# A change to a kernel

A Trainium2 kernel in raw Bass. Each change is traced through the code before it is run; then its result is given, and at the end why.

## The inputs

From the reference program:

~~~python
kernel_name = 'mk_xattn_ffn_d1_seqx_r2_876ec2'
~~~

The reference program's inputs, by name, type and shape:

~~~text
x: float32 [4, 1024, 512]
ctx_1024: float32 [4, 2048, 512]
mask_BxS_bf1: bool [4, 1024]
L0_xattn_W_q: float32 [512, 512]
L0_xattn_W_k: float32 [512, 512]
L0_xattn_W_v: float32 [512, 512]
L0_xattn_W_o: float32 [512, 512]
L0_ffn_rhs: float32 [512, 512]
~~~

## The kernel

This version passes the check below. Parts that the changes do not touch are left out, as marked.

~~~python
import math
from contextlib import ExitStack
import concourse.bass as bass
from concourse import mybir
F32, F32R, BF16, U8, I32 = mybir.dt.float32, mybir.dt.float32r, mybir.dt.bfloat16, mybir.dt.uint8, mybir.dt.int32
ALU, ACT, AX = mybir.AluOpType, mybir.ActivationFunctionType, mybir.AxisListType
B, SQ, SK, D, H = 4, 1024, 2048, 512, 16
DH = D // H
G = 4
P = 128
KC = D // P
QB = 512
KT = SK // P
STEPS = 2 * KT
LAG = 2
RING = 4
CTX_HALF = 256
ROWS = 256
EPS = 1e-5
ROUND = 1.5 * 2 ** 23
CLIP = 50.0
SAFE_NORMS = 0.96 * CLIP * CLIP * DH
CREDIT = 1
THIRDS = 3
BOTH = {
    0: [("load_xr", 0), ("O", 0, 0)], 1: [("O", 0, 1)], 2: [("load_raw", 1), ("O", 0, 2)],
    3: [("K", 0, 0)], 4: [("K", 0, 1)], 5: [("K", 0, 2)], 6: [("K", 0, 3)],
    7: [("quant", 0), ("N", 0, "k"), ("V", 0, 0, 0)], 8: [("V", 0, 0, 1), ("stats", 0)], 9: [("whole", 0), ("V", 0, 0, 2), ("apply", 0)],
    10: [("T", 0), ("V", 0, 1, 0)], 11: [("V", 0, 1, 1)], 12: [("V", 0, 1, 2), ("X", 0)],
    13: [("split", 1), ("load_x", 1), ("F", 0), ("O", 1, 0)], 14: [("load_xr", 1), ("O", 1, 1)],
    15: [("load_raw", 2), ("O", 1, 2), ("stats", 1)],
    16: [("K", 1, 0), ("apply", 1)], 17: [("K", 1, 1)], 18: [("K", 1, 2), ("X", 1)], 19: [("load_x", 2), ("K", 1, 3)],
    20: [("N", 1, "k"), ("Q", 0)], 21: [("Q", 1)], 22: [("Q", 2)], 23: [("Q", 3), ("quant", 1)],
    24: [("N", 2, "q"), ("V", 1, 0, 0)], 25: [("whole", 1), ("V", 1, 0, 1)], 26: [("V", 1, 0, 2), ("bound",)],
    27: [("next_orows",), ("T", 1), ("V", 1, 1, 0)], 28: [("V", 1, 1, 1)], 29: [("V", 1, 1, 2), ("flag",)],
    30: [("F", 1), ("split", 2)],
}
ALONE = {
    0: [("load_raw", 1), ("load_x", 1), ("K", 0, 0)], 1: [("load_raw", 2), ("K", 0, 1)],
    2: [("K", 0, 2), ("stats", 0)], 3: [("K", 0, 3), ("apply", 0)],
    4: [("X", 0), ("stats", 1), ("apply", 1), ("V", 0, 0, 0)], 5: [("X", 1), ("N", 0, "k"), ("split", 1), ("V", 0, 1, 0)],
    6: [("load_x", 2), ("Q", 0)], 7: [("Q", 1)], 8: [("Q", 2)], 9: [("Q", 3)],
    10: [("K", 1, 0)], 11: [("N", 2, "q"), ("K", 1, 1)], 12: [("K", 1, 2)], 13: [("K", 1, 3)],
    14: [("split", 2), ("V", 1, 0, 0)], 15: [("N", 1, "k"), ("bound",), ("V", 1, 1, 0), ("flag",)],
}
for at, done in tuple(ALONE.items()):
    ALONE[at] = [q for p in done for q in ([p[:-1] + (third,) for third in range(THIRDS)] if p[0] == "V" else [p])]
PIECES = "KVXQOTFN"
SOON = "KQN"
STAGE_C = ("O", "T", "F", "next_orows", "load_xr", "quant", "whole")
DIRECT = (3, 8)
class Segment:
    def __init__(self, a, b, c, prev, more, batches, parts, direct=(), last_a=False):
        self.a, self.b, self.c = a, b, c
        self.prev = prev
        self.last_a = last_a
        self.more = more
        self.batches, self.parts = batches, parts
        self.n = (batches[1] - batches[0]) * (parts[1] - parts[0])
        self.plan = BOTH if b else ALONE
        assert all(kt < KT - RING for kt in direct)
        self.direct = direct
        self.added = [kt for kt in range(KT) if kt not in direct]
        self.adds = len(self.added) - 1
    def at(self, slot):
        return [p for p in self.plan.get(slot, []) if (self.c if p[0] in STAGE_C else self.a)]
    def pieces(self, slot):
        return [p for p in self.at(slot) if p[0] in PIECES]
    def tiles(self):
        out = []
        for slot in range(STEPS):
            for p in self.pieces(slot):
                if p[0] not in "VO" or p[-1] == 0:
                    out.append(p[:-1] if p[0] in "VO" else p)
        return out
    def nth(self, *tile):
        return self.tiles().index(tile) + 1
    def adds_to(self, kt):
        return max(self.added.index(kt), 1) if kt in self.added else None
SEGMENTS = [
    Segment(1, 0, 0, 0, 0, (-1, 0), (0, 3)),
    Segment(1, 0, 0, 0, 0, (-1, 0), (3, 4)),
    Segment(1, 1, 0, 0, 1, (0, 1), (0, 1)),
    Segment(1, 1, 0, 1, 1, (0, 1), (1, 4)),
    Segment(1, 1, 1, 1, 1, (1, 2), (0, 4)),
    Segment(1, 1, 1, 1, 1, (2, 3), (0, 3)),
    Segment(1, 1, 1, 1, 1, (2, 3), (3, 4), last_a=True),
# ... lines 88 to 92 left out
FIRST_B, FIRST_C = (min(s for s, g in enumerate(SEGMENTS) if on(g)) for on in (lambda g: g.b, lambda g: g.c))
for before, segment in zip(SEGMENTS, SEGMENTS[1:]):
    segment.direct_before = before.direct
    assert segment.n == 1 or not segment.prev or segment.direct == before.direct
STAGED = 12
COUNTS = {
# ... lines 99 to 101 left out
    "q_loaded0": (0, 64, 0), "q_loaded1": (0, 64, 0),
    **{f"{part}_stored{n}": (lambda seg, n=n: 0 if not seg.a else 16 * STAGED // 4 if not seg.b else 16 * STAGED // 2 if n < 2 else 0)
       for part in ("hi", "lo") for n in range(4)},
    "v_stored": (64, 0, 0), "o_stored": (0, 64, 0), "y_stored": (0, 0, 32),
# ... lines 106 to 119 left out
class Counter:
    def __init__(self, sems, s, it):
        self.sems, self.it, self.s = sems, it, s
        self.seg = SEGMENTS[s] if s < len(SEGMENTS) else None
    def per(self, name, seg):
        if callable(COUNTS[name]):
            return COUNTS[name](seg)
        a, b, c = COUNTS[name]
        return a * seg.a + b * seg.b + c * seg.c
    def wait_alone(self, eng, name, k):
        self.wait(eng, name, k)
        eng.sem_inc(self.sems["waits_alone"], 1)
    def wait(self, eng, name, k):
        base = CREDIT + sum(self.per(name, g) * g.n for g in SEGMENTS[:self.s]) + k
        if self.seg is None or self.seg.n == 1:
            if base >= 1:
                eng.wait_ge(self.sems[name], base)
            return
        per = self.per(name, self.seg)
        assert base >= 1, (name, k, self.s)
        eng.wait_ge(self.sems[name], self.it * per + base if per else base)
def program(nc, x, ctxT, mask, wqT, wkT, wvT, woT, rhsT, out):
    es = ExitStack()
    with es:
        def sb(name, shape, dt=F32):
            return es.enter_context(nc.sbuf_tensor(name, shape, dt))
        def pb(name, shape, dt=F32):
            return es.enter_context(nc.psum_tensor(name, shape, dt))
        def sem(name):
            return es.enter_context(nc.semaphore(name))
        k_parts = nc.dram_tensor("k_parts", (B * G, 2, P, SK), F32).ap()
        q_parts = nc.dram_tensor("q_parts", (B * G, 2, P, SQ), F32).ap()
        v_parts = nc.dram_tensor("v_parts", (B * G, P, KT, P), F32).ap()
        o_parts = nc.dram_tensor("o_parts", (B * G, 2, P, SQ), F32).ap()
        recip_row = nc.dram_tensor("recip_row", (G, QB), F32).ap()
# ... lines 155 to 211 left out
        def stage_of(seg, n):
            hi, lo, bufs = (stage_hi, stage_lo, 2) if seg.b else (stages_alone[:, 0], stages_alone[:, 1], 4)
            return hi[:, n % bufs, :], lo[:, n % bufs, :], n % bufs, n // bufs
        def squares_of(seg, n):
            at = v_stage[:, :] if seg.b else alone[:, 3 * D:4 * D] if n == 0 else probs[:, 0, n, :]
            return at.bitcast(BF16).rearrange("p (m t) -> p m t", m=KC)
        class Buffers:
            def __init__(self, seg, t):
                self.raw, self.hi, self.lo, self.x_in = raw, ctx_hi, ctx_lo, x_in[:, :]
                if not seg.b:
                    if t == 1:
                        self.raw = alone[:, 0:KC * CTX_HALF].rearrange("p (k t) -> p k t", k=KC)
                        self.hi, self.lo = split_alone[:, 0], split_alone[:, 1]
                        self.x_in = alone[:, 2 * D:3 * D]
# ... lines 226 to 238 left out
        NCONST = 6
        def runs(eng, body, between):
            for s, seg in enumerate(SEGMENTS):
                if s in (FIRST_B, FIRST_C):
                    between(Counter(sems, s, 0))
                if seg.n == 1:
                    body(seg, Counter(sems, s, 0), 0)
                else:
                    with eng.Fori(0, seg.n) as it:
                        body(seg, Counter(sems, s, it), it)
        TAIL = SQ // P
# ... lines 250 to 262 left out
        def load_rows(sp, c):
            for part in range(2):
                sp.dma_start(t_rows[c % 2][part][:, :, :].bitcast(F32),
                             o_parts[(B - 1) * G:B * G, part, :, c * ROWS:(c + 1) * ROWS].rearrange("g p t -> p g t")) \
                    .then_inc(ts[f"rows_loaded{c}"], 16)
        def load_residuals(sp, ct, half):
            if half == 0:
                ct.wait_alone(sp, "step_summed", -LAG)
                ct.wait_alone(sp, "add_done", -1)
            sp.dma_start(t_x[:, half * 4:half * 4 + 4, :], x[first_tile + half * 4:first_tile + half * 4 + 4, :, :].rearrange("t p d -> p t d")) \
                .then_inc(ts[f"x_loaded{half}"], 16)
        def last_rows_sync(sp):
            t_start.wait_alone(sp, "o_stored", 0)
            for c in range(G // 2, G):
                sp.wait_ge(ts["o_full"], 2 * (c - 1))
                load_rows(sp, c)
            for t in range(TAIL):
                sp.wait_ge(ts["y_added"], t + 1)
                sp.dma_start(out[first_tile + t, :, :], t_n[:, t, :]).then_inc(ts["y_stored"], 16)
            sp.wait_ge(ts["y_stored"], 16 * TAIL)
            t_start.wait_alone(sp, "y_stored", 0)
        def last_rows_tensor(pe, three_passes):
            t_start.wait(pe, "exp_done", 0)
            def project(t):
                if t % 2 == 0:
                    pe.wait_ge(ts[f"rows_loaded{t // 2}"], 32)
                if t >= 4:
                    pe.wait_ge(ts["x1_done"], t - 3)
                hi, lo = t_rows[t // 2 % 2]
                rows = slice(t % 2 * P, (t % 2 + 1) * P)
                three_passes(scores[:, t % 4, :], (lambda kc: hi[:, kc, rows], lambda kc: lo[:, kc, rows]),
                             (lambda kc: w_hi["o"][:, kc, :], lambda kc: w_lo["o"][:, kc, :]), None).then_inc(ts["o_full"], 1)
            def transpose(t):
                pe.wait_ge(ts["q8_ready"], t + 1)
                if t >= 2:
                    pe.wait_ge(ts["qT_copied"], t - 1)
                for kc in range(KC):
                    last = nc.tensor.transpose(tile[:, t % 2, 0:QB // 2].bitcast(BF16)[:, kc * P:(kc + 1) * P],
                                               t_q8[:, t, kc * P:(kc + 1) * P], ident_bf[:, :])
                last.then_inc(ts["t_full"], 1)
            def feed_forward(t):
                pe.wait_ge(ts["qT_copied"], t + 1)
                if t >= 2:
                    pe.wait_ge(ts["y_scaled"], t - 1)
                elif t == 0:
                    t_start.wait(pe, "sums_copied", 0)
                for kc in range(KC):
                    last = nc.tensor.matmul((wsum, dsum)[t % 2][:, :], t_qT[:, t, kc, :], rhs_q[:, kc, :],
                                            start=(kc == 0), stop=(kc == KC - 1))
                last.then_inc(ts["f_full"], 1)
# ... lines 313 to 319 left out
            def apply(t):
                act.wait_ge(ts["shifted"], t + 1)
                nc.scalar.activation(t_n[:, t, :], t_x[:, t, :], ACT.Identity, bias=t_var[:, t:t + 1], scale=t_rstd[:, t:t + 1]) \
                    .then_inc(ts["applied"], 1)
            def whole(t):
                act.wait_ge(ts["rounded"], t + 1)
                nc.scalar.activation(t_q8[:, t, :], t_n[:, t, :], ACT.Copy, bias=-ROUND).then_inc(ts["q8_ready"], 1)
            def copy(t):
                act.wait_ge(ts["t_full"], t + 1)
                nc.scalar.copy(t_qT[:, t, :, :], tile[:, t % 2, 0:QB // 2].bitcast(BF16).rearrange("p (k t) -> p k t", k=KC)) \
                    .then_inc(ts["qT_copied"], 1)
# ... lines 331 to 336 left out
            def link(ins):
                nonlocal chain
                chain += 1
                ins.then_inc(ts["chain"], 1)
                dve.wait_ge(ts["chain"], chain)
            def residual(t):
                dve.wait_ge(ts[f"x_loaded{t // 4}"], 16)
                dve.wait_ge(ts["o_full"], t + 1)
                nc.vector.scalar_tensor_tensor(t_x[:, t, :], scores[:, t % 4, :], mask_f[:, first_tile + t:first_tile + t + 1],
                                               t_x[:, t, :], ALU.mult, ALU.add).then_inc(ts["x1_done"], 1)
                dve.wait_ge(ts["x1_done"], t + 1)
                link(nc.vector.bn_stats(t_stats[:, t, :], t_x[:, t, :]))
                link(nc.vector.bn_aggr(t_mean_var[:, t, :], t_stats[:, t, :]))
                nc.vector.tensor_scalar(t_var[:, t:t + 1], t_mean_var[:, t, 1:2], EPS, None, ALU.add).then_inc(ts["var_ready"], 1)
            def shift(t):
                dve.wait_ge(ts["rstd_ready"], t + 1)
                nc.vector.tensor_scalar(t_var[:, t:t + 1], t_rstd[:, t:t + 1], t_mean_var[:, t, 0:1], -1.0, ALU.mult, ALU.mult) \
                    .then_inc(ts["shifted"], 1)
            def quantise(t):
                dve.wait_ge(ts["applied"], t + 1)
                link(nc.vector.tensor_reduce(t_amax[:, t:t + 1], t_n[:, t, :], AX.X, ALU.max, apply_absolute_value=True))
                link(nc.vector.tensor_scalar(t_scale[:, t:t + 1], t_amax[:, t:t + 1], 1e-12, 1.0 / 127.0, ALU.max, ALU.mult))
                link(nc.vector.reciprocal(t_inv[:, t:t + 1], t_scale[:, t:t + 1]))
                nc.vector.tensor_scalar(t_n[:, t, :], t_n[:, t, :], t_inv[:, t:t + 1], ROUND, ALU.mult, ALU.add).then_inc(ts["rounded"], 1)
            def scale(t):
                dve.wait_ge(ts["f_full"], t + 1)
                nc.vector.scalar_tensor_tensor(t_n[:, t, :], (wsum, dsum)[t % 2][:, :], t_scale[:, t:t + 1], rhs_scale[:, :],
                                               ALU.mult, ALU.mult).then_inc(ts["y_scaled"], 1)
# ... lines 365 to 372 left out
        def last_rows_gpsimd(pool, normalise):
            def power(t):
                pool.wait_ge(ts["var_ready"], t + 1)
                nc.gpsimd.tensor_tensor(t_rstd[:, t:t + 1], t_var[:, t:t + 1], minus_half[:, :], ALU.pow).then_inc(ts["rstd_ready"], 1)
            def add(t):
                pool.wait_ge(ts["y_scaled"], t + 1)
                nc.gpsimd.tensor_tensor(t_n[:, t, :], t_n[:, t, :], t_x[:, t, :], ALU.add).then_inc(ts["y_added"], 1)
            for t in range(TAIL + 2):
                if t < TAIL:
                    power(t)
                if t == 1:
                    normalise(Counter(sems, len(SEGMENTS) - 1, 0), 0)
                if t >= 2:
                    add(t - 2)
        @block.sync
        def _(sp):
# ... lines 389 to 394 left out
            def load_last():
                sp.dma_start(rhs_raw[:, :, :], rhsT).then_inc(rhs_loaded, 16)
                sp.dma_start(mask_u8[:, :], mask).then_inc(mask_loaded, 16)
            def load_k(c, j, quarter):
                src = k_parts[bass.ds(j, 1), :, :, quarter * 4 * P:(quarter + 1) * 4 * P]
                for part in range(2):
                    for twice in range(2):
                        at = 64 * twice + 32 * part
                        sp.dma_start(k_stack[at:at + DH, quarter, :, :].bitcast(F32),
                                     src[:, part].rearrange("o (h d) t -> d (o h) t", d=DH)).then_inc(sems[f"k_loaded{quarter}"], 16)
            def load_v(j, quarter):
                sp.dma_start(v_sb[:, 4 * quarter:4 * quarter + 4, :],
                             v_parts[bass.ds(j, 1), :, 4 * quarter:4 * quarter + 4, :].rearrange("o p t n -> p (o t) n")) \
                    .then_inc(sems[f"v_loaded{quarter}"], 16)
            def load_q(j, qb):
                src = q_parts[bass.ds(j, 1), :, :, qb * QB:(qb + 1) * QB]
                for r in range(4):
                    sp.dma_start(q_stack[DH * r:DH * r + DH, qb, :, :].bitcast(F32),
                                 src[:, r // 2].rearrange("o (h d) t -> d (o h) t", d=DH)).then_inc(sems[f"q_loaded{qb}"], 16)
            def load_raw(dst, rows, half):
                sp.dma_start(dst, ctxT[bass.ds(rows, 1), :, :, half * CTX_HALF:(half + 1) * CTX_HALF].rearrange("o p k t -> p (o k) t")) \
                    .then_inc(sems["raw_loaded"], 16)
            def load_orows(b, c):
                for part, dst in ((0, row_hi), (1, row_lo)):
                    sp.dma_start(dst[:, :, :].bitcast(F32),
                                 o_parts[bass.ds((b - 1) * G, G), part, :, bass.ds(c * ROWS, ROWS)].rearrange("g p t -> p g t")) \
                        .then_inc(sems["orows_loaded"], 16)
            def iteration(seg, ct, b, c):
                j = b * G + c
                seen_hi = seen = stage = 0
                n_tile = {"V": 0}
                for slot in range(STEPS):
                    for p in seg.at(slot):
                        kind, t = p[0], p[-1]
                        if kind == "load_raw" and not (t == 2 and seg.last_a):
                            ct.wait_alone(sp, "ctx_split", t if seg.b else t - 1)
                            load_raw(Buffers(seg, t).raw[:, :, :], j + G + t // 2, t % 2)
                        elif kind == "next_orows":
                            ct.wait_alone(sp, "tile_full", seg.nth("Q", 3) if seg.a else seg.nth("O", 1))
                            ct.wait_alone(sp, "o_stored", 32)
                            if not seg.more:
                                for n in range(G // 2):
                                    load_rows(sp, n)
                                continue
                            load_orows(*((b + 1, 0) if isinstance(c, int) and c == G - 1 else (b, c + 1)))
                        elif kind == "load_xr":
                            ct.wait_alone(sp, "y_added", t)
                            sp.dma_start(xr[:, :], x[bass.ds((j - G) * 2 + t, 1), :, :].rearrange("o p d -> p (o d)")) \
                                .then_inc(sems["xr_loaded"], 16)
                        elif kind == "bound":
                            ct.wait_alone(sp, "bound_ready", 1)
                            sp.dma_start(safe_row[:, :], safe[:, :]).then_inc(sems["bound_gathered"], 16)
                        elif kind == "load_x" and not (t == 2 and seg.last_a):
                            ct.wait_alone(sp, "tile_full", seg.nth("X", t - 1) if seg.b else 0 if t == 1 else seg.nth("X", 0))
                            sp.dma_start(Buffers(seg, t).x_in, x[bass.ds((j + G) * 2 + t, 1), :, :].rearrange("o p d -> p (o d)")) \
                                .then_inc(sems["x_loaded"], 16)
                    if seg is SEGMENTS[FIRST_B - 1] and slot in (3, 5, 7, 9):
                        if slot == 3:
                            for n in [f"{part}_stored{n}" for part in ("hi", "lo") for n in range(4)]:
                                ct.wait_alone(sp, n, 0)
                            load_q(0, 0)
                        else:
                            load_k(ct, 0, (slot - 5) // 2)
                    if slot == 0 and seg.b:
                        for n in [f"{part}_stored{n}" for part in ("hi", "lo") for n in range(4)] + ["v_stored"]:
                            ct.wait_alone(sp, n, 0)
                        ct.wait_alone(sp, "scores_full", 0)
                        load_k(ct, j, 3)
                        load_q(j, 1)
                    if slot == 2 and seg.b:
                        ct.wait_alone(sp, "step_summed", 0)
                        load_v(j, 3)
                    if seg.b and seg.more:
                        if slot == 17:
                            ct.wait_alone(sp, "scores_full", 2 * KT)
                            load_q(j + 1, 0)
                        for quarter in range(3):
                            if slot == KT + 4 * quarter + 4:
                                ct.wait_alone(sp, "scores_full", 2 * (KT + 4 * quarter + 4))
                                load_k(ct, j + 1, quarter)
                            if slot == KT + 4 * quarter + 6 - (quarter == 2):
                                ct.wait_alone(sp, "step_summed", KT + 4 * quarter + 4)
                                load_v(j + 1, quarter)
                    for first, k, on in ((0, 0, seg.prev), (KT, 1, seg.b)):
                        if not on:
                            continue
                        if slot == first + 2:
                            ct.wait_alone(sp, "denoms_copied", k)
                            sp.dma_start(den_c[:, :], denoms[0:P:DH, :]).then_inc(sems["denoms_spread"], 16)
                        if slot == first + 3 and not (seg.b or seg.c):
                            load_residuals(sp, ct, 1)
                        if slot == first + 5:
                            ct.wait_alone(sp, "recips_ready", k)
                            sp.dma_start(recip_row.rearrange("h (a j) -> (h a) j", j=G * QB // P), recip_c[:, :]).then_inc(sems["recips_stored"], 16)
                        if slot == first + 6:
                            ct.wait_alone(sp, "recips_stored", 16 * k)
                            sp.dma_start(denoms[:, :], recip_row[:, None, :].broadcast_to((G, DH, QB))) \
                                .then_inc(sems["recips_loaded"], 16)
                        if slot == first + 10:
                            ct.wait_alone(sp, "attn_split", k)
                            jo = j + k - 1 if k == 0 else j
                            qo = (1 - k) * QB
                            for part, src in ((0, o_hi[:, :].bitcast(F32)), (1, sums[:, :])):
                                sp.dma_start(o_parts[bass.ds(jo, 1), part, :, qo:qo + QB].rearrange("o p t -> (o p) t"), src) \
                                    .then_inc(sems["o_stored"], 16)
                    for p in seg.pieces(slot):
                        kind = p[0]
                        if kind in "KQX":
                            seen_hi += 1
                        if kind in "KQ":
                            if kind == "K":
                                m, dst, width, at = p[2], k_parts, CTX_HALF, c * 2 * CTX_HALF + p[1] * CTX_HALF
                            else:
                                m, dst, width, at = p[1], q_parts, ROWS, c * ROWS
                            hi, lo, s, _ = stage_of(seg, stage)
                            for part, ready, src, n in ((0, "hi_done", hi, f"hi_stored{s}"), (1, "lo_done", lo, f"lo_stored{s}")):
                                ct.wait_alone(sp, ready, seen_hi)
                                sp.dma_start(dst[bass.ds((b + 1) * G + m, 1), part, :, bass.ds(at, width)].rearrange("o p t -> (o p) t"),
                                             src.bitcast(F32)).then_inc(sems[n], 16)
                            stage += 1
                        if kind == "V" and p[3] == THIRDS - 1:
                            n_tile["V"] += 1
                            ct.wait_alone(sp, "v_copied", n_tile["V"])
                            sp.dma_start(v_parts[bass.ds((b + 1) * G, G), :, bass.ds(c * 4 + p[1] * 2 + p[2], 1), :].rearrange("g p o n -> p g (o n)"),
                                         v_stage[:, :].rearrange("p (g n) -> p g n", g=G)).then_inc(sems["v_stored"], 16)
                        if kind == "F":
                            ct.wait_alone(sp, "y_added", p[1] + 1)
                            sp.dma_start(out[bass.ds((j - G) * 2 + p[1], 1), :, :].rearrange("o p d -> p (o d)"), normed[:, :]) \
                                .then_inc(sems["y_stored"], 16)
            for s, seg in enumerate(SEGMENTS):
                if s == 0:
                    load_last()
                    Counter(sems, 0, 0).wait_alone(sp, "ctx_split", 1)
                if s == len(SEGMENTS) - 1:
                    load_residuals(sp, Counter(sems, s, 0), 0)
                if s == FIRST_B:
                    first = Counter(sems, s, 0)
                    first.wait_alone(sp, "v_stored", -64)
                    first.wait_alone(sp, "tile_full", 0)
                    for quarter in range(3):
                        load_v(0, quarter)
                if s == FIRST_C:
                    first = Counter(sems, s, 0)
                    sp.wait_ge(rhs_tiles, KC)
                    first.wait_alone(sp, "tile_full", 0)
                    first.wait_alone(sp, "o_stored", -32)
                    load_orows(seg.batches[0], 0)
                (b0, b1), (c0, c1) = seg.batches, seg.parts
                if seg.n == 1:
                    iteration(seg, Counter(sems, s, 0), b0, c0)
                elif seg.c and c1 == G:
                    for c in range(c0, c1):
                        iteration(seg, Counter(sems, s, c - c0), b0, c)
# ... lines 548 to 552 left out
        def _(pe):
            pe.wait_ge(const_made, NCONST)
            def three_passes(dst, stat, mov, third):
                (sh, sl), (mh, ml) = stat, mov
                todo = [(kc, s, m) for kc in range(KC) for s, m in ((sh, mh), (sl, mh), (sh, ml))]
                size = len(todo) // THIRDS
                lo, hi = (0, len(todo)) if third is None else (third * size, (third + 1) * size)
                for n in range(lo, hi):
                    kc, s, m = todo[n]
                    last = nc.tensor.matmul(dst, s(kc), m(kc), start=(n == 0), stop=(n == len(todo) - 1))
                return last
            def body(seg, ct, it):
# ... lines 565 to 588 left out
                def scores_of(n, pair):
                    qb, kt = divmod(n, KT)
                    if pair == 0 and kt == 0:
                        ct.wait(pe, f"q_loaded{qb}", 64)
                    if pair == 0 and qb == 0 and kt % 4 == 0:
                        ct.wait(pe, f"k_loaded{kt // 4}", 64)
                    ct.wait(pe, "exp_done", 2 * n + pair - 1)
                    for h in (2 * pair, 2 * pair + 1):
                        last = nc.tensor.matmul(scores[:, h, :], k_stack[:, kt // 4, h, (kt % 4) * P:(kt % 4 + 1) * P],
                                                q_stack[:, qb, h, :], start=True, stop=True)
                    last.then_inc(sems["scores_full"], 1)
                def sums_of(n, pair):
                    qb, kt = divmod(n % STEPS, KT)
                    if pair == 0 and kt == 0:
                        ct.wait(pe, "sums_copied", 2 * (n // STEPS) + qb)
                    if pair == 0 and qb == 0 and kt % 4 == 0:
                        ct.wait(pe, f"v_loaded{kt // 4}", 16)
                    ct.wait(pe, "probs_ready", 2 * n + pair + 1)
# ... lines 607 to 616 left out
                    if kt == KT - 1:
                        ct.wait(pe, "add_done", 2 * seg.adds * (2 * (n // STEPS) + qb + 1))
                        for h in range(G):
                            last = nc.tensor.matmul(dsum[DH * h:DH * h + DH, :], ones[:, :], acc[:, h, :],
                                                    start=not (seg.direct_before if n < 0 else seg.direct), stop=True)
                        last.then_inc(sems["acc_summed"], 1)
                for slot in range(STEPS):
                    summing = seg.prev and slot < LAG or seg.b and slot >= LAG
                    for pair in range(2):
                        if seg.b:
                            scores_of(slot, pair)
                    for p in seg.pieces(slot):
                        kind = p[0]
                        opening = kind not in "VO" or p[-1] == 0
                        if opening:
                            if e < 2:
# ... lines 633 to 637 left out
                        bank = (e - 1) % 2
                        full = kind not in "VO" or p[-1] == THIRDS - 1
                        third = None if kind not in "VO" else p[-1]
                        ctx = Buffers(seg, p[1])
                        if ct.s == 0 and kind in "KVQ" and p[1] == 0 and opening:
                            pe.wait_ge(w_done, "KVQ".index(kind) + 1)
                        if kind == "K":
# ... lines 645 to 690 left out
                        if full:
                            last.then_inc(sems["tile_full"], 1)
                    if summing and slot % 2 == 1:
                        for step in (slot - LAG - 1, slot - LAG):
                            for pair in range(2):
# ... lines 696 to 718 left out
            last_rows_tensor(pe, three_passes)
        @block.scalar
        def _(act):
            def weight_hi(i, w):
                act.wait_ge(w_loaded[w], 16)
                nc.scalar.copy(w_hi[w][:, :, :], probs[:, i, :, :]).then_inc(w_hi_done, 1)
            start = Counter(sems, 0, 0)
            start.wait(act, "raw_loaded", 16)
            nc.scalar.copy(ctx_hi[:, :, :], raw[:, :, :]).then_inc(sems["ctx_hi_done"], 1)
            weight_hi(0, "k")
            weight_hi(1, "v")
            weight_hi(2, "q")
            def between(ct):
                if ct.s == FIRST_B:
                    weight_hi(3, "o")
                    act.wait_ge(scale_full, 1)
                    nc.scalar.copy(rhs_scale[:, :], scores[:, 0, :]).then_inc(scale_copied, 1)
                    act.wait_ge(w_done, 4)
                    return
                for c in range(KC):
                    act.wait_ge(rhs_tiles, c + 1)
                    nc.scalar.copy(rhs_q[:, :, c * P:(c + 1) * P],
                                   tile[:, c % 2, 0:QB // 2].bitcast(BF16).rearrange("p (k n) -> p k n", k=KC)).then_inc(rhs_copied, 1)
            def body(seg, ct, it):
                full = hi = v = t = stage = 0
                for slot in range(STEPS):
                    if seg.b:
                        kt = slot % KT
                        for pair in range(2):
                            ct.wait(act, "scores_full", 2 * slot + pair + 1)
                            if pair == 0 and (seg.prev or slot >= RING):
                                old = slot - RING
                                ct.wait(act, "step_summed", old + 1)
                                oq, ok = divmod(old % STEPS, KT)
                                if ok in seg.added:
                                    ct.wait(act, "add_done", 2 * (seg.adds * (2 * (old // STEPS) + oq) + seg.adds_to(ok)))
                            nc.scalar.activation(probs[:, slot % RING, 2 * pair:2 * pair + 2, :], scores[:, 2 * pair:2 * pair + 2, :],
                                                 ACT.Exp, scale=1.0 / math.sqrt(DH)).then_inc(sems["exp_done"], 1)
                    for p in seg.at(slot):
                        kind = p[0]
                        if kind == "split" and not (p[1] == 2 and seg.last_a):
                            hf = p[1]
                            ct.wait(act, "raw_loaded", 16 * (hf + 1))
                            if seg.b:
                                ct.wait(act, "tile_full", seg.nth("V", hf - 1, 1))
                            else:
                                ct.wait(act, "tile_full", seg.nth("V", 0, 1) if hf == 2 else 0)
                            buffers = Buffers(seg, hf)
                            nc.scalar.copy(buffers.hi[:, :, :], buffers.raw[:, :, :]).then_inc(sems["ctx_hi_done"], 1)
                        if kind == "whole":
                            ct.wait(act, "rounded", p[1] + 1)
                            nc.scalar.activation(q8[:, :], normed[:, :], ACT.Copy, bias=-ROUND).then_inc(sems["q8_ready"], 1)
                        if kind not in PIECES or kind in "VO" and p[-1] < THIRDS - 1:
                            continue
                        full += 1
                        bank = (full - 1) % 2
                        if kind in "KXQVT":
                            ct.wait(act, "tile_full", full)
                        if kind in "KQ":
                            to, _, s, before = stage_of(seg, stage)
                            ct.wait(act, f"hi_stored{s}", 16 * before)
                            ct.wait(act, "lo_done", max(hi - 1, 0))
                            nc.scalar.copy(to, tile[:, bank, 0:ROWS]).then_inc(sems["hi_done"], 1)
                            if seg.b:
                                ct.wait(act, "v_stored", 16 * v)
                            ct.wait(act, "hi_done", hi + 1)
                            nc.scalar.activation(squares_of(seg, p[1] if kind == "K" else 2)[:, p[-1], :], to.bitcast(F32), ACT.Square).then_inc(sems["squared"], 1)
                            stage += 1
                            hi += 1
                        elif kind == "X":
                            ct.wait(act, "tile_full", seg.nth("O", p[1]) if seg.c else 0)
                            nc.scalar.copy(row_hi[:, :, p[1] * P:(p[1] + 1) * P],
                                           tile[:, bank, :].rearrange("p (k t) -> p k t", k=KC)).then_inc(sems["hi_done"], 1)
                            hi += 1
                        elif kind == "V":
                            ct.wait(act, "v_stored", 16 * v)
                            nc.scalar.copy(v_stage[:, :], tile[:, bank, :]).then_inc(sems["v_copied"], 1)
                            v += 1
                        elif kind == "T":
                            nc.scalar.copy(qT[:, :, :], tile[:, bank, 0:QB // 2].bitcast(BF16).rearrange("p (k t) -> p k t", k=KC)) \
                                .then_inc(sems["qT_copied"], 1)
                    for first, k, on in ((0, 0, seg.prev), (KT, 1, seg.b)):
                        if on and slot == first + 1:
                            ct.wait(act, "acc_summed", k)
                            ct.wait(act, "attn_normed", 2 * (k - 1))
                            nc.scalar.copy(denoms[:, :], dsum[:, :]).then_inc(sems["denoms_copied"], 1)
                            ct.wait(act, "o_stored", 32 * (k - 1))
                            nc.scalar.copy(sums[:, :], wsum[:, :]).then_inc(sems["sums_copied"], 1)
            runs(act, body, between)
            last_rows_scalar(act)
        @block.vector
        def _(dve):
            chain = [0]
            def link(ins):
                chain[0] += 1
                ins.then_inc(rhs_chain, 1)
                dve.wait_ge(rhs_chain, chain[0])
            nc.vector.memset(ones[:, :], 1.0).then_inc(const_made, 1)
            nc.vector.memset(ones_sq, 1.0).then_inc(const_made, 1)
            nc.vector.memset(minus_half[:, :], -0.5).then_inc(const_made, 1)
            link(nc.vector.memset(norms[:, :], 0.0))
            link(nc.vector.memset(head_sum[:, :, :], 0.0))
            for h in range(G):
                for g in range(G):
                    link(nc.vector.memset(head_sum[DH * h:DH * h + DH, g, g * G + h:g * G + h + 1], 1.0))
            def weight_lo(i, w):
                dve.wait_ge(w_hi_done, i + 1)
                nc.vector.tensor_tensor(w_lo[w][:, :, :], probs[:, i, :, :], w_hi[w][:, :, :].bitcast(F32), ALU.subtract).then_inc(w_done, 1)
            start = Counter(sems, 0, 0)
            start.wait(dve, "ctx_hi_done", 1)
            nc.vector.tensor_tensor(ctx_lo[:, :, :], raw[:, :, :], ctx_hi[:, :, :].bitcast(F32), ALU.subtract).then_inc(sems["ctx_split"], 1)
            weight_lo(0, "k")
            weight_lo(1, "v")
            weight_lo(2, "q")
            def between(ct):
                if ct.s == FIRST_C:
                    return
                dve.wait_ge(rhs_loaded, 16)
                link(nc.vector.tensor_reduce(w_amax[:, :], rhs_raw[:, :, :], AX.X, ALU.max, apply_absolute_value=True))
                link(nc.vector.tensor_scalar(w_scale[:, :], w_amax[:, :], 1e-12, 1.0 / 127.0, ALU.max, ALU.mult))
                dve.wait_ge(const_made, NCONST)
# ... lines 840 to 850 left out
            def iteration(seg, ct, it, clip):
                links = adds = lo = stage = var = 0
                i_c = it + sum(g.n for g in SEGMENTS[:ct.s] if g.c)
                def link2(ins):
                    nonlocal links
                    links += 1
                    ins.then_inc(sems["dve_chain"], 1)
                    ct.wait(dve, "dve_chain", links)
                def layer_stats(src, u):
                    nonlocal var
                    link2(nc.vector.bn_stats(stats[:, :], src))
                    dve.sem_inc(sems["waits_alone"], 1)
                    link2(nc.vector.bn_aggr(mean_var[:, u, :], stats[:, :]))
                    ct.wait(dve, "rstd_ready", var)
                    nc.vector.tensor_scalar(var_eps[:, u:u + 1], mean_var[:, u, 1:2], EPS, None, ALU.add).then_inc(sems["var_ready"], 1)
                    var += 1
                lo_exp, hi_exp = math.exp(-CLIP), math.exp(CLIP)
                def row_work(p):
                    nonlocal stage, lo
                    kind, t = p[0], p[1] if len(p) > 1 else 0
                    own = Buffers(seg, t)
                    if kind == "split" and not (t == 2 and seg.last_a):
                        ct.wait(dve, "ctx_hi_done", t + 1)
                        nc.vector.tensor_tensor(own.lo[:, :, :], own.raw[:, :, :], own.hi[:, :, :].bitcast(F32), ALU.subtract) \
# ... lines 875 to 882 left out
                    elif kind == "bound":
                        nc.vector.tensor_scalar(safe[:, :], norms[:, 0:1], norms[:, 1:2], SAFE_NORMS, ALU.mult, ALU.is_le) \
                            .then_inc(sems["bound_ready"], 1)
                    elif kind == "flag":
                        ct.wait(dve, "bound_gathered", 16)
                        nc.vector.tensor_reduce(all_safe[:, :], safe_row[:, :], AX.X, ALU.min).then_inc(sems["flag_ready"], 1)
                    elif kind == "quant":
# ... lines 890 to 895 left out
                        nc.vector.tensor_scalar(normed[:, :], normed[:, :], inv_scale[:, 0:1], ROUND, ALU.mult, ALU.add) \
                            .then_inc(sems["rounded"], 1)
                    if kind not in PIECES or kind in "VO" and p[-1] < THIRDS - 1:
                        return
                    full = seg.nth(*(p[:-1] if kind in "VO" else p))
# ... lines 901 to 912 left out
                        nc.vector.tensor_tensor(row_lo[:, :, cols], tile[:, bank, :].rearrange("p (k t) -> p k t", k=KC),
                                                row_hi[:, :, cols].bitcast(F32), ALU.subtract).then_inc(sems["lo_done"], 1)
                        lo += 1
                    elif kind == "O":
                        link2(nc.vector.tensor_copy(mask_cur[:, :], mask_f[:, bass.ds(i_c * 2 + t, 1)]))
                        ct.wait(dve, "tile_full", full)
                        ct.wait(dve, "xr_loaded", 16 * (t + 1))
                        nc.vector.scalar_tensor_tensor(xr[:, :], tile[:, bank, :], mask_cur[:, 0:1], xr[:, :], ALU.mult, ALU.add) \
                            .then_inc(sems["x1_done"], 1)
                        ct.wait(dve, "x1_done", t + 1)
                        layer_stats(xr[:, :], 1)
                    elif kind == "N":
                        ct.wait(dve, "tile_full", full)
                        nc.vector.tensor_reduce(norm[:, :], tile[0:H, bank, 0:ROWS], AX.X, ALU.max).then_inc(sems["norms_read"], 1)
                        ct.wait(dve, "norms_read", t + 1 if seg.b else (1, 3, 2)[t])
                        col = slice(0, 1) if p[2] == "k" else slice(1, 2)
                        link2(nc.vector.tensor_tensor(norms[:, col], norms[:, col], norm[:, :], ALU.max))
                    elif kind == "F":
                        ct.wait(dve, "tile_full", full)
                        nc.vector.scalar_tensor_tensor(normed[:, :], tile[:, bank, :], row_scale[:, 0:1], rhs_scale[:, :], ALU.mult, ALU.mult) \
                            .then_inc(sems["y_scaled"], 1)
                for slot in range(STEPS):
                    if seg.b and slot:
                        for p in seg.at(slot - 1):
                            if p[0] not in SOON:
                                row_work(p)
                    if seg.b:
                        qb, kt = divmod(slot, KT)
                        for pair in range(2):
                            heads = slice(2 * pair, 2 * pair + 2)
                            now = probs[:, slot % RING, heads, :]
                            ct.wait(dve, "exp_done", 2 * slot + pair + 1)
                            if clip:
                                nc.vector.tensor_scalar(now, now, hi_exp, lo_exp, ALU.min, ALU.max).then_inc(sems["probs_ready"], 1)
                                ct.wait(dve, "probs_ready", 2 * slot + pair + 1)
                            else:
                                dve.sem_inc(sems["probs_ready"], 1)
                            if pair == 1:
                                for p in seg.at(slot):
                                    if p[0] in SOON:
                                        row_work(p)
                            if kt in seg.added[1:]:
                                first = kt == seg.added[1]
                                if first:
                                    ct.wait(dve, "acc_summed", qb)
                                else:
                                    ct.wait(dve, "add_done", adds - 1)
                                other = probs[:, (slot - 1) % RING, heads, :] if first else acc[:, heads, :]
                                nc.vector.tensor_tensor(acc[:, heads, :], other, now, ALU.add).then_inc(sems["add_done"], 1)
                                adds += 1
                    for first, k, on in ((0, 0, seg.prev), (KT, 1, seg.b)):
                        if on and slot == first + 4:
                            ct.wait(dve, "denoms_spread", 16 * k)
                            nc.vector.reciprocal(recip_c[:, :], den_c[:, :]).then_inc(sems["recips_ready"], 1)
                    if not seg.b:
                        for p in seg.at(slot):
                            row_work(p)
                assert not seg.at(STEPS - 1)
                assert links == 7 * seg.a + 14 * seg.c, links
            def body(seg, ct, it):
                if not seg.b:
                    iteration(seg, ct, it, False)
                    return
                ct.wait_alone(dve, "flag_ready", 0)
                is_safe = dve.value_load(all_safe[0:1, 0:1], min_val=0, max_val=1)
                with dve.If(is_safe == 0):
                    iteration(seg, ct, it, True)
                with dve.Else():
                    iteration(seg, ct, it, False)
            runs(dve, body, between)
            last_rows_vector(dve)
        @block.gpsimd
        def _(pool):
            nc.gpsimd.memset(ident[:, :], 0.0).then_inc(const_made, 1)
            nc.gpsimd.memset(ident_bf[:, :], 0.0).then_inc(const_made, 1)
            pool.wait_ge(const_made, 5)
            nc.gpsimd.affine_select(out=ident[:, :], in_=ident[:, :], compare_op=ALU.not_equal, fill=1.0,
                                    base=0, pattern=[[-1, P]], channel_multiplier=1)
            nc.gpsimd.affine_select(out=ident_bf[:, :], in_=ident_bf[:, :], compare_op=ALU.not_equal, fill=1.0,
                                    base=0, pattern=[[-1, P]], channel_multiplier=1).then_inc(const_made, 1)
            def normalise(ct, k):
                ct.wait(pool, "recips_loaded", 16 * k)
                ct.wait(pool, "sums_copied", k)
                nc.gpsimd.tensor_tensor(o_hi[:, :], sums[:, :], denoms[:, :], ALU.mult).then_inc(sems["attn_normed"], 1)
                nc.gpsimd.tensor_tensor(sums[:, :], sums[:, :], denoms[:, :], ALU.mult).then_inc(sems["attn_normed"], 1)
                ct.wait(pool, "attn_normed", 2 * k)
                nc.gpsimd.tensor_tensor(sums[:, :], sums[:, :], o_hi[:, :].bitcast(F32), ALU.subtract).then_inc(sems["attn_split"], 1)
            def body(seg, ct, it):
                var = 0
                def power(u):
                    nonlocal var
                    var += 1
                    ct.wait(pool, "var_ready", var)
                    nc.gpsimd.tensor_tensor(rstd[:, u:u + 1], var_eps[:, u:u + 1], minus_half[:, :], ALU.pow).then_inc(sems["rstd_ready"], 1)
                for slot in range(STEPS):
                    for p in seg.at(slot):
                        if p[0] == "stats" or p[0] == "O" and p[2] == THIRDS - 1:
                            power(0 if p[0] == "stats" else 1)
                        if p[0] == "F":
                            ct.wait(pool, "y_scaled", p[1] + 1)
                            nc.gpsimd.tensor_tensor(normed[:, :], normed[:, :], xr[:, :], ALU.add).then_inc(sems["y_added"], 1)
                    for first, k, on in ((0, 0, seg.prev), (KT, 1, seg.b)):
                        if on and slot == first + 8 and (seg.b or seg.c):
                            normalise(ct, k)
            runs(pool, body, lambda ct: None)
            last_rows_gpsimd(pool, normalise)
def kernel(**inputs):
    import numpy as np
    import concourse.bacc as bacc
    from concourse.bass_utils import run_bass_kernel_spmd
    def chunks(w):
        return np.ascontiguousarray(w.reshape(KC, P, D).transpose(1, 0, 2))
    ctx = np.asarray(inputs["ctx_1024"])
    arrays = {
        "x": np.ascontiguousarray(inputs["x"]).reshape(B * SQ // P, P, D),
        "ctxT": np.ascontiguousarray(ctx.reshape(B * G, SK // G, KC, P).transpose(0, 3, 2, 1)),
        "mask": np.ascontiguousarray(np.asarray(inputs["mask_BxS_bf1"]).reshape(B * SQ // P, P).T).view(np.uint8),
        "wqT": chunks(np.asarray(inputs["L0_xattn_W_q"]).T), "wkT": chunks(np.asarray(inputs["L0_xattn_W_k"]).T),
        "wvT": chunks(np.asarray(inputs["L0_xattn_W_v"]).T), "woT": chunks(np.asarray(inputs["L0_xattn_W_o"]).T),
        "rhsT": chunks(np.asarray(inputs["L0_ffn_rhs"]).T),
    }
    nc = bacc.Bacc("TRN2", target_bir_lowering=False, num_devices=1)
    args = {n: nc.dram_tensor(n, a.shape, mybir.dt.from_np(a.dtype), kind="ExternalInput").ap() for n, a in arrays.items()}
    y = nc.dram_tensor("y", (B * SQ // P, P, D), F32, kind="ExternalOutput").ap()
    program(nc, out=y, **args)
    r = run_bass_kernel_spmd(nc, [arrays], core_ids=[0])
    return r.results[0]["y"].reshape(B, SQ, D)
~~~

## The check

Each version is built for the chip and then run in the instruction-level simulator with its race detector on. The run must end, and the outputs must be finite and agree with the reference within bounds. A version can fail by a data race, a semaphore race, a deadlock, NaN or inf, wrong values, a read of memory that it has not written, or a refusal by the build. The simulator fills memory that was never written with NaN and refuses most reads of bytes that still belong to an earlier tile.

## Change 1, to the kernel above

~~~diff
--- before.py
+++ after.py
@@ -46,7 +46,7 @@
 for at, done in tuple(ALONE.items()):
     ALONE[at] = [q for p in done for q in ([p[:-1] + (third,) for third in range(THIRDS)] if p[0] == "V" else [p])]
 PIECES = "KVXQOTFN"
-SOON = "KQN"
+SOON = "KQXN"
 STAGE_C = ("O", "T", "F", "next_orows", "load_xr", "quant", "whole")
 DIRECT = (3, 8)
 class Segment:
@@ -478,26 +478,26 @@
                     for first, k, on in ((0, 0, seg.prev), (KT, 1, seg.b)):
                         if not on:
                             continue
-                        if slot == first + 2:
+                        if slot == first + 3:
                             ct.wait_alone(sp, "denoms_copied", k)
                             sp.dma_start(den_c[:, :], denoms[0:P:DH, :]).then_inc(sems["denoms_spread"], 16)
                         if slot == first + 3 and not (seg.b or seg.c):
                             load_residuals(sp, ct, 1)
-                        if slot == first + 5:
+                        if slot == first + 6:
                             ct.wait_alone(sp, "recips_ready", k)
                             sp.dma_start(recip_row.rearrange("h (a j) -> (h a) j", j=G * QB // P), recip_c[:, :]).then_inc(sems["recips_stored"], 16)
-                        if slot == first + 6:
+                        if slot == first + 7:
                             ct.wait_alone(sp, "recips_stored", 16 * k)
                             sp.dma_start(denoms[:, :], recip_row[:, None, :].broadcast_to((G, DH, QB))) \
                                 .then_inc(sems["recips_loaded"], 16)
-                        if slot == first + 10:
+                        if slot == first + 11:
                             ct.wait_alone(sp, "attn_split", k)
                             jo = j + k - 1 if k == 0 else j
                             qo = (1 - k) * QB
                             for part, src in ((0, o_hi[:, :].bitcast(F32)), (1, sums[:, :])):
                                 sp.dma_start(o_parts[bass.ds(jo, 1), part, :, qo:qo + QB].rearrange("o p t -> (o p) t"), src) \
                                     .then_inc(sems["o_stored"], 16)
-                    for p in seg.pieces(slot):
+                    for p in seg.pieces(slot - 1 if seg.b else slot):
                         kind = p[0]
                         if kind in "KQX":
                             seen_hi += 1
@@ -754,7 +754,8 @@
                                     ct.wait(act, "add_done", 2 * (seg.adds * (2 * (old // STEPS) + oq) + seg.adds_to(ok)))
                             nc.scalar.activation(probs[:, slot % RING, 2 * pair:2 * pair + 2, :], scores[:, 2 * pair:2 * pair + 2, :],
                                                  ACT.Exp, scale=1.0 / math.sqrt(DH)).then_inc(sems["exp_done"], 1)
-                    for p in seg.at(slot):
+                    late = seg.b
+                    for p in seg.at(slot) if not late else [q for q in seg.at(slot) if q[0] not in PIECES] + seg.pieces(slot - 1):
                         kind = p[0]
                         if kind == "split" and not (p[1] == 2 and seg.last_a):
                             hf = p[1]
@@ -798,7 +799,7 @@
                             nc.scalar.copy(qT[:, :, :], tile[:, bank, 0:QB // 2].bitcast(BF16).rearrange("p (k t) -> p k t", k=KC)) \
                                 .then_inc(sems["qT_copied"], 1)
                     for first, k, on in ((0, 0, seg.prev), (KT, 1, seg.b)):
-                        if on and slot == first + 1:
+                        if on and slot == first + 2:
                             ct.wait(act, "acc_summed", k)
                             ct.wait(act, "attn_normed", 2 * (k - 1))
                             nc.scalar.copy(denoms[:, :], dsum[:, :]).then_inc(sems["denoms_copied"], 1)
@@ -948,7 +949,7 @@
                             else:
                                 dve.sem_inc(sems["probs_ready"], 1)
                             if pair == 1:
-                                for p in seg.at(slot):
+                                for p in seg.at(slot - 1):
                                     if p[0] in SOON:
                                         row_work(p)
                             if kt in seg.added[1:]:
@@ -961,7 +962,7 @@
                                 nc.vector.tensor_tensor(acc[:, heads, :], other, now, ALU.add).then_inc(sems["add_done"], 1)
                                 adds += 1
                     for first, k, on in ((0, 0, seg.prev), (KT, 1, seg.b)):
-                        if on and slot == first + 4:
+                        if on and slot == first + 5:
                             ct.wait(dve, "denoms_spread", 16 * k)
                             nc.vector.reciprocal(recip_c[:, :], den_c[:, :]).then_inc(sems["recips_ready"], 1)
                     if not seg.b:
@@ -1012,7 +1013,7 @@
                             ct.wait(pool, "y_scaled", p[1] + 1)
                             nc.gpsimd.tensor_tensor(normed[:, :], normed[:, :], xr[:, :], ALU.add).then_inc(sems["y_added"], 1)
                     for first, k, on in ((0, 0, seg.prev), (KT, 1, seg.b)):
-                        if on and slot == first + 8 and (seg.b or seg.c):
+                        if on and slot == first + 9 and (seg.b or seg.c):
                             normalise(ct, k)
             runs(pool, body, lambda ct: None)
             last_rows_gpsimd(pool, normalise)
~~~

### Trace

1. Hunks in order.
 - `SOON = "KQXN"`: X joins the kinds that VectorE handles inside pair 1 (`tile`, `row_hi`, `row_lo`, `lo_done`).
 - SP, denominator chain: `den_c` load first+2→3, `recip_row` store 5→6, `denoms` reload 6→7, `o_parts` store 10→11 (`denoms_spread`, `recips_stored`, `recips_loaded`, `o_stored`).
 - SP, pieces: `seg.pieces(slot - 1 if seg.b else slot)` moves the stores of K, Q, V and F one slot later.
 - ScalarE: with `seg.b`, non-pieces of the slot come first, then the pieces of slot-1.
 - ScalarE: the copies of `dsum`→`denoms` and `wsum`→`sums` move first+1→2.
 - VectorE: SOON pieces come from `seg.at(slot - 1)`.
 - VectorE: reciprocal first+4→5.
 - GpSimd: `normalise` first+8→9.

2. Do the edges of the shifted loops lose a piece? At slot 0, `self.plan.get(-1, [])` returns an empty list. The last entry of BOTH is slot 30, handled at slot 31, and `assert not seg.at(STEPS - 1)` still holds. Nothing is dropped.

3. Does the order of `lo_done` change against `hi_done`? Slot 18 holds K(1,2), X(1). ScalarE at slot 19 does K then X; VectorE in pair 1 of slot 19 does K then X; K(1,3) follows at slot 20 on both. Slot 12 holds V(0,1,2), X(0); X is handled at slot 13 on both. SP counts `seen_hi` over the same sequence. The orders agree.

4. Can TensorE wait on a tile bank whose release now lies behind its own later scores? The bank waits are partly left out; taking tile e-2 as the one that must be released, slot 20 opens N(1,k) and Q(0). Their predecessors are X(1) (slot 18) and K(1,3) (slot 19). K(1,3) is read by ScalarE at slot 20 after the exponentials of slot 20, and by VectorE in pair 1 of slot 20. Both need only the scores of slot 20, which `scores_of(slot, pair)` issues before the pieces of that slot. Slot 13: O(1,0) follows X(0), read at slot 13, same reasoning. Slot 27: V(1,1,0) follows V(1,0), full at slot 26, copied at slot 27 after its exponentials. No cycle in these cases.

5. The stage buffers: K(0,2) reaches ScalarE at slot 6 and waits `hi_stored0` for 16. SP stores K(0,0) at slot 4, after `hi_done` 1 and `lo_done` 1 (VectorE, slot 4 pair 1). That is ahead of need. The squares in `v_stage`: Q(0) writes where K(1,0) lay, but ScalarE first waits `tile_full` for Q(0), which counts N(1,k) before it.

6. The accumulators: the last steps of a query block are summed on TensorE at slot first+1. ScalarE copies at first+2, and TensorE's next opening sum, at slot first+3, waits `sums_copied`. ScalarE at slot 18 needs K(1,1) full (slot 17) and exponentials of slot 18, neither of which needs TensorE's slot-19 sums. This holds.

7. SP's own order: which waits in `seg.at(slot)` rely on a DMA that SP itself issues, now a slot later? `load_xr` 1 at slot 14 waits `y_added` 1, a GpSimd increment, and is not moved. `next_orows` at slot 27 waits `ct.wait_alone(sp, "o_stored", 32)`. The store of `o_parts` for k = 1 was at slot 16+10 = 26; it is now at 16+11 = 27. Within a slot, the loop `for p in seg.at(slot)` comes before the block with `slot == first + 11`. Does the value 32 include that store?

8. Counting `o_stored`: `COUNTS` gives 64 per iteration of b. The first b segment has `prev` 0, so iteration 0 issues only the k = 1 store, 2 × 16 = 32. Each later iteration issues k = 0 (32) and k = 1 (32). Through the k = 0 store of iteration i the total is 32 + 64(i-1) + 32 = 64i; through its k = 1 store, 64i + 32. So offset 32 asks for the k = 1 store of the same iteration.

9. Could an unprinted initial value of `o_stored` shift this by 32? Three waits fix the scale. At `FIRST_C`, four iterations of b precede, so `-32` gives 256 - 32 = 224, and the stores issued are 32 + 3 × 64 = 224, the last of them holding the first query half of head group 3 that `load_orows` needs. At the end, `t_start.wait_alone(sp, "o_stored", 0)` asks for 64N, exactly reached by the last segment's k = 0 store. ScalarE's `32 * (k - 1)` at k = 1 asks for 64i, the k = 0 store that must release `sums`. CREDIT adds one on the wait side; for these data-protecting waits to mean what they guard, the semaphore can start with that one only.

10. First segment with c (index 4, i = 4), slot 27: `next_orows` waits 4 × 64 + 32 = 288, credit aside. Issued so far: 224 before the segment, plus 32 at slot 11 (k = 0), 256. The remaining 32 come from the DMA that stands later in the same slot-27 body on the same SP stream. SP's sequencer cannot issue it while it stands on the wait; the Trainium skill, on DMA engines, says that a DMA's semaphore waits sit on the issuing sequencer before dispatch. No other printed engine increments `o_stored`. In the old code the store at slot 26 had been issued before this wait.

11. Consequences: SP stops for good, so no further K, V or Q loads or stores follow, and the other engines run dry on `k_loaded`, `v_stored` or `o_stored`. This holds on every schedule, because it is one queue's program order. The earlier segments have c = 0 and do not contain `next_orows`, and nothing found above fails before it.

12. Weighing: the piece shifts, the bank releases and the sum copies close where printed. The moved `o_parts` store against the unmoved `next_orows` wait is certain and is met in the first iteration with stage c. The forecast is a hang.

Verdict before the run: it deadlocks (chance of passing: 4 in 100).

### Result

The version deadlocked.

~~~text
DeadlockException: Deadlock detected!
simulate(): machine quiescent with 11 timeline(s) still parked — deadlock:
  Core 0: SP waits for an instruction of its own.
  The program has branches, so an instruction said to be still to come may never run.
  Core 0: SP is stuck at I-1441 (EventSemaphore, just before kernel.py:419): o_stored (Sem123) is 257 and must be >= 289. SP I-1446 (DMACopy, kernel.py:498) would add 16, but comes 4 instructions after this wait, on the same engine; 35 more instructions would add to it.
  Core 0: PE is stuck at I-5587 (Matmult, kernel.py:597): exp_done (Sem134) is 319 and must be >= 320. ACT I-11401 (Activation, kernel.py:755) adds 1 on each pass of its loop, and ACT is stuck in that loop at I-12071; 383 more instructions would add to it.
  Core 0: DVE is stuck at I-18267 (EventSemaphore, just before kernel.py:962): exp_done (Sem134) is 319 and must be >= 320. ACT I-11401 (Activation, kernel.py:755) adds 1 on each pass of its loop, and ACT is stuck in that loop at I-12071; 383 more instructions would add to it.
  Core 0: PL is stuck at I-23681 (TensorTensor, kernel.py:1007): var_ready (Sem150
~~~

## Trying a fix

Steps 7 to 10 found it. SP's I-1441 stands at 257 and needs 289, the trace's 256 and 288 plus the credit; I-1446, still to come on SP, is the moved store. Scheduling `next_orows` at slot 28 restores store before wait, keeping `first + 11`.

~~~diff
--- before.py
+++ after.py
@@ -33,5 +33,5 @@
     20: [("N", 1, "k"), ("Q", 0)], 21: [("Q", 1)], 22: [("Q", 2)], 23: [("Q", 3), ("quant", 1)],
     24: [("N", 2, "q"), ("V", 1, 0, 0)], 25: [("whole", 1), ("V", 1, 0, 1)], 26: [("V", 1, 0, 2), ("bound",)],
-    27: [("next_orows",), ("T", 1), ("V", 1, 1, 0)], 28: [("V", 1, 1, 1)], 29: [("V", 1, 1, 2), ("flag",)],
+    27: [("T", 1), ("V", 1, 1, 0)], 28: [("next_orows",), ("V", 1, 1, 1)], 29: [("V", 1, 1, 2), ("flag",)],
     30: [("F", 1), ("split", 2)],
 }
~~~

SP now issues both `o_parts` DMAs in slot 27 and waits for their full count in slot 28. Their source needs `attn_split`, which GpSimd reaches without this wait. The rows are next used in a later iteration or the tail, and no count changes. The main risk is a race hidden by the deadlock in later segments or the tail, where reuse guards are partly left out; the printed ones close, so a pass is likely. Chance of passing: 85 in 100.

The patched version passed the check.

The run confirms that the check passes with `next_orows` at slot 28; the patched version was not run on a chip. The patch cures the fault: the k = 1 store is issued before the wait that counts it. It gives up one slot of lead for `load_orows`, and for `load_rows` where `seg.more` is 0. Setting the store back to `first + 10` would be another place, at the price of one line of the change. The forecast rests partly on left-out reuse guards, as it says. No shifted hunk was tested alone.

## Why change 1 failed

A wait cannot be met by a DMA whose issue lies behind it on the same queue; here the count could not be reached without that DMA. This comes from the program order of SP's code and from the Trainium skill on DMA engines, where a semaphore wait is held on the issuing sequencer. Before the change, the store at slot 26 stood one slot ahead of the wait, so the block order inside a slot did not matter. A chip would hang too (not run).

The trace in hindsight. The forecast of a hang was right. Step 10 decided it, on the counts of steps 8 and 9, and these steps hold.

Step 9 inferred the starting value of `o_stored` from other waits because its setup is left out; the message bears it out. Step 4 assumed the left-out bank waits, and the patched version, which keeps the shifted pieces, shows no deadlock there in the simulator. Step 11 listed `k_loaded` and `v_stored` for the starved engines; the message names `exp_done` for PE and DVE, downstream of ACT, whose own wait is not printed. ACT likely stands at V(1,1,2), on a `v_stored` that SP would have supplied later in slot 27. The trace named no second fault, and the run of the patched version showed none.

To carry over. When a DMA, or any other increment, is moved later on an engine's queue, or a wait is moved earlier, find each wait on that same queue whose count needs the increment, and check the order of blocks inside the shared slot as well as the slot numbers.
